# A change to a kernel

A Trainium2 kernel in raw Bass. Each change is traced through the code before it is run; then its result is given, and at the end why.

## The inputs

From the reference program:

~~~python
kernel_name = 'mk_decoder_postln_d1_seqx_r4_8a495b'
~~~

The reference program's inputs, by name, type and shape:

~~~text
x: float32 [4, 512, 256]
ctx_1024: float32 [4, 1601, 256]
L0_attn_in_proj_w: float32 [768, 256]
L0_attn_in_proj_b: float32 [768]
L0_attn_out_proj_w: float32 [256, 512]
L0_attn_out_proj_b: float32 [256]
L0_attn_dyn_w: float32 [240, 256]
L0_attn_dyn_b: float32 [240]
L0_xattn_w_q: float32 [256, 1024]
L0_xattn_w_kv: float32 [256, 2048]
L0_xattn_w_out: float32 [1024, 256]
L0_xattn_b_out: float32 [256]
L0_ffn_Wg: float32 [256, 8]
L0_ffn_W1: float32 [8, 256, 512]
L0_ffn_b1: float32 [8, 512]
L0_ffn_W2: float32 [8, 512, 256]
L0_ffn_b2: float32 [8, 256]
~~~

## The kernel

This version passes the check below. Parts that the changes do not touch are left out, as marked.

~~~python
from contextlib import ExitStack
import concourse.bass as bass
from concourse import mybir
P = 128
F32 = mybir.dt.float32
F32R = mybir.dt.float32r
U32 = mybir.dt.uint32
ALU = mybir.AluOpType
ACT = mybir.ActivationFunctionType
AX = mybir.AxisListType
B, N, E = 4, 512, 256
EC = E // P
NC = N // P
M = 1601
SH_, SD = 16, 16
TAPS, PAD_L = 15, 7
XH, XD = 16, 64
PAIRS = XH // 2
QUADS = XH // 4
MT = (M + P - 1) // P
M_LAST = M - (MT - 1) * P
CW = 402
KC0 = [0, CW, 2 * CW, M - CW]
NE, HID, TOPK = 8, 512, 2
HC = HID // P
QKV = 3 * E
DYN = SH_ * TAPS
ALLW = QKV + DYN
HALF = ALLW // 2
EPS = 1e-5
def sems(ctx, nc, names):
    return {n: ctx.enter_context(nc.semaphore(n)) for n in names.split()}
# ... lines 33 to 60 stand in the diff
        tap = sb("tap", [P, B, SH_, TAPS])
        tmx = sb("tmx", [P, B, SH_])
        tden = sb("tden", [P, B, SH_])
        cprod = sb("cprod", [P, B, E])
        csum = sb("csum", [P, 2, E])
        cat = sb("cat", [P, B, 2 * E])
        cat_hi = sb("cat_hi", [P, 2, 2 * E], F32R)
        cat_lo = sb("cat_lo", [P, 2, 2 * E], F32R)
# ... lines 69 to 75 left out
        ps_qkv = ctx.enter_context(nc.psum_tensor("ps_qkv", [P, 2, 512], F32))
        ps_cat = ctx.enter_context(nc.psum_tensor("ps_cat", [P, 512], F32))
        ps_q = ctx.enter_context(nc.psum_tensor("ps_q", [P, B, E], F32))
        ps_w = ctx.enter_context(nc.psum_tensor("ps_w", [P, 512], F32))
        wgt = ps_w[:, 0:B * B * SH_].rearrange("p (t i h) -> p t i h", t=B, i=B)
        mx, den = (ps_w[:, (B + j) * B * SH_:(B + j + 1) * B * SH_].rearrange("p (t h) -> p t h", t=B) for j in range(2))
        ps_out = ctx.enter_context(nc.psum_tensor("ps_out", [P, 512], F32))
        ps_x1 = ctx.enter_context(nc.psum_tensor("ps_x1", [P, 512], F32))
# ... lines 84 to 90 stand in the diff
        def run(steps, order):
            for c in range(NC + 2):
                for name in order.split():
                    step, d = steps[name[0]]
                    if (0 if d < 1 else 1) <= c + d < NC:
                        if len(name) > 1:
                            step(c + d, int(name[1:]))
                        else:
                            step(c + d)
        @block.sync
        def _(sp):
# ... lines 102 to 105 left out
            for c in range(NC):
# ... lines 107 to 111 left out
                if c == 0:
                    sp.dma_start(bias[:, 0:QKV], a["b_in"].broadcast_to([P, QKV])).then_inc(s["b_in"], 16)
                    sp.dma_start(bias[:, QKV:ALLW], a["b_dyn"].broadcast_to([P, DYN])).then_inc(s["b_in"], 16)
                    sp.dma_start(X[:], a["x"].rearrange("(t p) e -> p t e", p=P)).then_inc(s["res_in"], 16)
# ... lines 116 to 118 left out
            for n in range(NC * B):
                c, t = n // B, n % B
                sp.wait_ge(s["x1_hi_done"], n + 1)
                sp.dma_start(x1_hi[t][:, :, c * P:(c + 1) * P], x1s_hi[:, n % 2].bitcast(F32)).then_inc(x1_out[n % 2], 16)
                sp.wait_ge(s["x1_lo_done"], n + 1)
                sp.dma_start(x1_lo[t][:, :, c * P:(c + 1) * P], x1s_lo[:, n % 2].bitcast(F32)).then_inc(x1_out[n % 2], 16)
            for q in x1_out:
                sp.wait_ge(q, 16 * NC * B)
        @block.gpsimd
        def _(pool):
            pool.memset(ones[:], 1.0)
            pool.memset(neghalf[:], -0.5)
            pool.memset(ident[:], 0.0).then_inc(s["pstep"], 1)
            pool.wait_ge(s["pstep"], 1)
            nc.gpsimd.affine_select(out=ident[:], in_=ident[:], compare_op=ALU.not_equal, fill=1.0, base=0,
                                    pattern=[[-1, P]], channel_multiplier=1).then_inc(s["const_ready"], 1)
            def split_x(c):
                pool.wait_ge(s["x_hi_done"], c + 1)
                nc.gpsimd.tensor_tensor(xT_lo[:, c % 2], xT[:, c % 2], xT_hi[:, c % 2].bitcast(F32),
                                        ALU.subtract).then_inc(s["x_lo_done"], 1)
# ... lines 139 to 154 left out
            def deviation(c):
# ... lines 156 to 159 left out
                nc.gpsimd.tensor_scalar(shift[:], mv[:, :, 0], -1.0, None, ALU.mult).then_inc(s["shift_half"], 1)
                pool.wait_ge(s["rstd_done"], c + 1)
                pool.wait_ge(s["shift_half"], c + 1)
                nc.gpsimd.tensor_tensor(shift[:], shift[:], rstd[:], ALU.mult).then_inc(s["shift_done"], 1)
            split_x(0)
            split_x(1)
            for c in range(NC):
                logits = qkv[:, c % 2, :, QKV:ALLW].rearrange("p t (h k) -> p t h k", k=TAPS)
                pool.wait_ge(s["tap_max"], c + 1)
                for t in range(B):
                    ins = nc.gpsimd.tensor_tensor(tap[:, t], logits[:, t],
                                                  tmx[:, t].unsqueeze(2).broadcast_to([P, SH_, TAPS]), ALU.subtract)
                ins.then_inc(s["tap_sub"], 1)
                pool.wait_ge(s["tap_inv"], c + 1)
                for t in range(B):
                    ins = nc.gpsimd.tensor_tensor(tap[:, t], tap[:, t],
                                                  tden[:, t].unsqueeze(2).broadcast_to([P, SH_, TAPS]), ALU.mult)
                ins.then_inc(s["tap_w"], 1)
                pool.wait_ge(s["tap_w"], c + 1)
                for t in range(B):
                    conv(c, t)
                    if t == 1 and c + 2 < NC:
# ... lines 182 to 187 stand in the diff
            pe.wait_ge(s["fold_in"], 48)
            for kc in range(EC):
                for ec in range(EC):
                    ins = nc.tensor.matmul(ps_qkv[:, kc, 0:DYN], wv_nat[:, ec, kc * P:(kc + 1) * P], dynT[:, ec],
                                           start=ec == 0, stop=ec == EC - 1)
            ins.then_inc(s["fold_mm"], 1)
            pe.wait_ge(s["step"], 3)
            for ec in range(EC):
# ... lines 196 to 198 left out
            def project(c, t):
# ... lines 200 to 202 left out
                for h in range(2):
# ... lines 204 to 206 left out
                    else:
                        pe.wait_ge(s["qkv_ready"], 2 * (n - 1) + h + 1)
# ... lines 209 to 219 left out
                    nc.tensor.matmul(ps_qkv[:, h, 0:HALF], sel[:], bias2[:, h * HALF:(h + 1) * HALF],
                                     start=False, stop=True).then_inc(s["qkv_mm"], 1)
            def turn_cat(c, t):
# ... lines 223 to 233 left out
            def project_out(c, t):
# ... lines 235 to 239 left out
                need(pe, s["y_ready"], n)
                for q, (cc, ww) in enumerate(((cat_hi, wo_hi), (cat_lo, wo_hi), (cat_hi, wo_lo))):
                    for j in range(2 * EC):
                        ins = nc.tensor.matmul(ps_out[:, 0:E], cc[:, n % 2, j * P:(j + 1) * P], ww[:, j],
                                               start=q == 0 and j == 0, stop=False)
                nc.tensor.matmul(ps_out[:, 0:E], sel[:], bo2[:], start=False, stop=True).then_inc(s["out_mm"], 1)
            def turn_x1(c, t):
                n = B * c + t
                pe.wait_ge(s["x1_done"], n + 1)
                need(pe, s["x1_lo_done"], n)
                for k in range(EC):
# ... lines 251 to 260 stand in the diff
                act.wait_ge(x_in[c % 2], 16 * EC * (c // 2 + 1))
                if c >= 2:
                    act.wait_ge(s["qkv_mm"], 2 * B * (c - 1))
                nc.scalar.copy(xT_hi[:, c % 2], xT[:, c % 2]).then_inc(s["x_hi_done"], 1)
            def exp_taps(c):
                act.wait_ge(s["tap_sub"], c + 1)
                nc.scalar.activation(tap[:], tap[:], ACT.Exp).then_inc(s["tap_exp"], 1)
# ... lines 268 to 270 left out
            def high_cat(c, t):
                n = B * c + t
                act.wait_ge(s["cat_tr"], n + 1)
                need(act, s["out_mm"], n - 1)
                nc.scalar.copy(cat_hi[:, n % 2], ps_cat[:]).then_inc(s["cat_hi_done"], 1)
            def high_x1(c, t):
                n = B * c + t
                act.wait_ge(s["x1_tr"], n + 1)
                if n >= 2:
                    act.wait_ge(x1_out[n % 2], 32 * (n // 2))
                nc.scalar.copy(x1s_hi[:, n % 2], ps_x1[:, 0:E].rearrange("p (k n) -> p k n", k=EC))\
                    .then_inc(s["x1_hi_done"], 1)
            def take(c, t):
# ... lines 284 to 287 left out
                for h in range(2):
                    act.wait_ge(s["qkv_mm"], 2 * n + h + 1)
                    nc.scalar.copy(qkv[:, c % 2, t, h * HALF:(h + 1) * HALF], ps_qkv[:, h, 0:HALF])\
                        .then_inc(s["qkv_ready"], 1)
            def give_queries(c):
                act.wait_ge(s["qkv_ready"], 2 * B * (c + 1))
                need(act, s["q_used"], c)
                nc.scalar.copy(ps_q[:], qkv[:, c % 2, :, 0:E]).then_inc(s["q_ready"], 1)
            def normalise(c):
                act.wait_ge(s["shift_done"], c + 1)
# ... lines 298 to 303 stand in the diff
            act.wait_ge(s["fold_evac"], 1)
            nc.scalar.copy(w_hi[:, :, QKV:ALLW], w_raw[:, :, QKV:ALLW]).then_inc(s["w_hi_done"], 1)
            act.wait_ge(s["step"], 2)
            nc.scalar.copy(sel[:], sel_raw[:])
            act.wait_ge(s["fold_evac"], 2)
            nc.scalar.copy(bias2[:], bias[:]).then_inc(s["bias_hi"], 1)
            for t in range(B):
                take(0, t)
            give_queries(0)
            split_x(1)
            act.wait_ge(s["wo_in"], 16)
            nc.scalar.copy(wo_hi[:], wo_raw[:]).then_inc(s["w_hi_done"], 1)
# ... lines 316 to 323 stand in the diff
            def link(ins):
                done[0] += 1
                ins.then_inc(s["step"], 1)
                dve.wait_ge(s["step"], done[0])
            link(nc.vector.memset(sel_raw[:], 0.0))
            nc.vector.memset(sel_raw[0:1], 1.0)
            link(nc.vector.memset(sel_raw[32:33], 1.0))
# ... lines 331 to 336 left out
            nc.vector.tensor_copy(w_raw[:, :, QKV:ALLW], ps_qkv[:, :, 0:DYN]).then_inc(s["fold_evac"], 1)
# ... lines 338 to 341 left out
            for part, cols in enumerate((slice(0, QKV), slice(QKV, ALLW))):
                dve.wait_ge(s["w_hi_done"], part + 1)
                nc.vector.tensor_tensor(w_lo[:, :, cols], w_raw[:, :, cols], w_hi[:, :, cols].bitcast(F32),
                                        ALU.subtract).then_inc(s["w_lo_done"], 1)
# ... lines 346 to 358 left out
            def tap_maxima(c):
                dve.wait_ge(s["qkv_ready"], 2 * B * (c + 1))
                logits = qkv[:, c % 2, :, QKV:ALLW].rearrange("p t (h k) -> p t h k", k=TAPS)
                nc.vector.tensor_reduce(tmx[:], logits, AX.X, ALU.max).then_inc(s["tap_max"], 1)
            def attend(c, part):
                k, v = (qkv[:, c % 2, :, j * E:(j + 1) * E] for j in (1, 2))
                if part == 0:
                    need(dve, s["attn_done"], c)
                    dve.wait_ge(s["q_ready"], c + 1)
# ... lines 368 to 370 left out
                    ins.then_inc(s["q_used"], 1)
                    dve.wait_ge(s["q_used"], c + 1)
                elif part == 1:
# ... lines 374 to 376 left out
                    nc.vector.tensor_tensor(sc[:], sc[:], mx.unsqueeze(2).broadcast_to([P, B, B, SH_]),
                                            ALU.subtract).then_inc(s["score_sub"], 1)
# ... lines 379 to 401 left out
            def low_cat(c, t):
                n = B * c + t
                dve.wait_ge(s["cat_hi_done"], n + 1)
                nc.vector.tensor_tensor(cat_lo[:, n % 2], ps_cat[:], cat_hi[:, n % 2].bitcast(F32),
                                        ALU.subtract).then_inc(s["cat_lo_done"], 1)
            def residual(c, t):
# ... lines 408 to 410 left out
                elif t == 0:
                    dve.wait_ge(s["x1_done"], n)
                dve.wait_ge(s["out_mm"], n + 1)
                nc.vector.tensor_tensor(y[:, t], ps_out[:, 0:E], X[:, t * NC + c], ALU.add).then_inc(s["y_ready"], 1)
                dve.wait_ge(s["y_ready"], n + 1)
# ... lines 416 to 418 left out
            def statistics(c):
                for t in range(B):
                    ins = nc.vector.bn_aggr(mv[:, t], st[:, t])
                ins.then_inc(s["var_ready"], 1)
            def low_x1(c, t):
                n = B * c + t
                dve.wait_ge(s["x1_hi_done"], n + 1)
                if n >= 2:
# ... lines 427 to 441 stand in the diff
    return [[("MX", p, c, h, q) for h in range(2)] for c in range(4) for q in range(NC)]
# ... lines 443 to 457 stand in the diff
    def some(k):
        for _ in range(k):
            if maxima:
                steps.extend(maxima.pop(0))
    for t in range(MT):
        some(MX_BEFORE[t])
        steps.append(("S", p, t))
        some(MX_BEHIND[t])
        before, behind = more.get(t, ((), ()))
        steps.extend(before)
        if t % 2 == 1 and t >= 3:
            steps += [("PV", p, t - 3), ("PV", p, t - 2)]
        steps.extend(behind)
# ... lines 471 to 480 left out
        for t, (before, behind) in part.items():
# ... lines 482 to 484 left out
def one_round(first=False, batch_ends=False, last=False):
    own = {1: ([], [("K", 1, 2), ("K", 1, 3)])}
    loads = {0: ([], ([] if last else [("LDB",)]) + [("LDA",)]), 10: ([], [("WA",)])}
    if batch_ends:
        loads = join(loads, {0: ([], [("LDC",)]), 2: ([], [("X1",)]), 5: ([], [("CX", 0)]), 8: ([], [("CX", 1)])})
    tail = [("SH", 1)] + ([] if last else first_keys(0))
    steps = block(0, join(own, loads, {} if first else chain(1, 1)), maxima_of(1), tail)
# ... lines 492 to 499 left out
class Count:
    def __init__(self, before, steps, prev):
        self.before, self.here, self.prev, self.jobs, self.njobs = before, {}, prev, {}, 0
        self.prologue = not prev
        self.total = {}
        for st in steps:
            for k in self.keys(st, None):
                self.total[k] = self.total.get(k, 0) + 1
# ... lines 508 to 517 left out
    def start(self):
        self.njobs = 0
    def of(self, key):
        return self.before.get(key, 0) + self.here.get(key, 0)
    def slot(self):
        return self.njobs % RING
    def job(self, st):
        if st in self.jobs:
            slot, n = self.jobs[st]
            return slot, self.before.get("ring%d" % slot, 0) + n
        slot, n = self.prev[st]
        return slot, self.before.get("ring%d" % slot, 0) + n
# ... lines 530 to 536 left out
def walk(eng, handle):
    def run(i, steps, before, prev):
        n = Count(before, steps, prev)
        n.start()
        for st in steps:
            handle(i, n, st)
            n.take(st)
        return n
# ... lines 545 to 557 left out
    with eng.Fori(0, QUADS - 2) as j:
        run(QUADS * (B - 1) + 1 + j, inner, before(3 * (B - 1) + j, B - 1), left)
    run(QUADS * B - 1, one_round(last=True), before(3 * B - 1, B - 1), left)
WA_W = EC * (P + P + 2 * P) + 2 * E
WB_W = EC * 2 * P
class FirstLoads:
    def __init__(self, nc, ctx):
        self.ctx_raw, self.wa_raw, self.wb_raw = (
            ctx.enter_context(nc.sbuf_tensor(n, shape, F32))
            for n, shape in (("ctx_raw", [P, EC, M]), ("wa_raw", [P, WA_W]), ("wb_raw", [P, WB_W])))
        self.xbo = ctx.enter_context(nc.sbuf_tensor("xbo", [P, E], F32))
        self.sems = sems(ctx, nc, "ctx_in wa_in wb_in xbo_in")
    def start(self, sp, a):
        sp.dma_start(self.ctx_raw[:], a["ctxT"][0].rearrange("(k p) m -> p k m", p=P))\
            .then_inc(self.sems["ctx_in"], 16)
# ... lines 573 to 578 stand in the diff
    def __init__(self, nc, ctx):
        def sb(name, shape):
            return ctx.enter_context(nc.sbuf_tensor("ex_" + name, shape, F32, side="right"))
        self.raw = [sb(f"raw{u}", [P, WW]) for u in range(STG)]
        self.b1c, self.wg, self.b2_raw = sb("b1c", [P, NE, HC]), sb("wg", [P, EC, NE]), sb("b2_raw", [NE, E])
        self.sems = sems(ctx, nc, "raw_in0 raw_in1 small_in")
        self.raw_in = [self.sems[f"raw_in{u}"] for u in range(STG)]
    def load(self, sp, a, e):
        sp.dma_start(self.raw[e % STG][:], a["pack_e"][e][:, 0:WW]).then_inc(self.raw_in[e % STG], 16)
    def start(self, sp, a):
        sp.dma_start(self.wg[:], a["Wg"].rearrange("(k p) e -> p k e", p=P)).then_inc(self.sems["small_in"], 16)
        sp.dma_start(self.b2_raw[:], a["b2"]).then_inc(self.sems["small_in"], 16)
# ... lines 591 to 609 stand in the diff
        row_one = sb("row_one", [P, P], F32R)
        v = sb("v", [P, MT, 4 * XD])
        pexp = sb("pexp", [P, NPB, 2, N])
        total = [sb(f"total{p}", [P, 2, N]) for p in range(2)]
        parts = sb("parts", [P, 2, NC, 4])
        negmax = sb("negmax", [P, NC, P])
        pv_sb, sums, inv, att = (sb(x, [P, N]) for x in ("pv_sb", "sums", "inv", "att"))
        att_hi, att_lo = sb("att_hi", [P, N], F32R), sb("att_lo", [P, N], F32R)
        ps_s = ctx.enter_context(nc.psum_tensor("ps_s", [P, 2, 2, N], F32))
        ps_pv = ctx.enter_context(nc.psum_tensor("ps_pv", [P, N], F32))
        ps_ring = ctx.enter_context(nc.psum_tensor("ps_ring", [P, RING, 512], F32))
        s = sems(ctx, nc, "ones_set zero_set scores_ready exp_done pv_done add_done pv_copied att_ready "
                          "k_hi_done q_hi_done shift_ready x1_in ctx_hi_done ctx_lo_done "
                          "wa_hi_done wa_lo_done wb_hi_done wb_lo_done att_done att_hi_done bias_added filled0 filled1 filled2 "
                          "drained0 drained1 drained2 inv_ready")
        s.update(loads.sems)
        filled = [s[f"filled{r}"] for r in range(RING)]
        drained = [s[f"drained{r}"] for r in range(RING)]
# ... lines 628 to 651 left out
        def _(sp):
            def handle(i, n, st):
# ... lines 654 to 656 left out
                if kind == "LDC":
                    need(sp, s["ctx_lo_done"], n.of("CX"))
                    sp.dma_start(ctx_raw[:], a["ctxT"][bass.ds(next_batch(i), 1)]
                                 .rearrange("b (k p) m -> p (b k) m", p=P)).then_inc(s["ctx_in"], 16)
                elif kind == "LDA":
                    need(sp, s["wa_lo_done"], n.of("WA"))
                    sp.dma_start(wa_raw[:], a["pack_a"][bass.ds(pack_at(i), 1)].rearrange("b p w -> p (b w)"))\
                        .then_inc(s["wa_in"], 16)
                elif kind == "LDB":
                    need(sp, s["wb_lo_done"], n.of("WB"))
                    sp.dma_start(wb_raw[:], a["pack_b"][bass.ds(pack_at(i), 1)].rearrange("b p w -> p (b w)"))\
                        .then_inc(s["wb_in"], 16)
                elif kind == "X1":
                    if not n.prologue:
                        slot, c = n.job(("K", 1, 3))
                        sp.wait_ge(filled[slot], c)
# ... lines 673 to 679 stand in the diff
            def take_bank(n):
                r = n.slot()
                need(pe, drained[r], n.of("ring%d" % r))
                return r
            def project(out, terms):
                for q, (w, x) in enumerate(terms):
                    ins = nc.tensor.matmul(out, w, x, start=q == 0, stop=q == len(terms) - 1)
                return ins
            def handle(i, n, st):
                kind = st[0]
                if kind == "S":
                    p, t = st[1:]
                    if t == 0:
                        r, c = n.job(("SH", p))
                        pe.wait_ge(drained[r], c)
# ... lines 695 to 702 left out
                elif kind == "PV":
                    p, t = st[1:]
                    if t == 0:
                        need(pe, s["pv_copied"], n.of("COPY"))
                        if p == 0:
                            r, c = n.job(("V", MT - 1))
                            pe.wait_ge(drained[r], c)
                    pe.wait_ge(s["exp_done"], n.of("PV") + 1)
                    m, buf = rows(t), pexp_buffer(t)
                    for h in range(2):
                        at = (2 * p + h) * XD
                        ins = nc.tensor.matmul(ps_pv[half(h), :], v[0:m, t, at:at + XD], pexp[0:m, buf, h, :],
                                               start=t == 0, stop=t == MT - 1)
                    ins.then_inc(s["pv_done"], 1)
                elif kind == "K":
                    p, c = st[1:]
# ... lines 719 to 728 stand in the diff
                    project(ps_ring[:, r, 0:CW], terms).then_inc(filled[r], 1)
                elif kind == "Q":
                    p = st[1]
                    r = take_bank(n)
                    pe.wait_ge(s["x1_in"], 32 * n.of("X1"))
                    terms = [(w_kq(wh, p, 1, k), (xh if ch else xl)[:, k, :])
                             for wh, ch in ((1, 1), (0, 1), (1, 0)) for k in range(EC)]
                    project(ps_ring[:, r, :], terms).then_inc(filled[r], 1)
# ... lines 737 to 744 stand in the diff
                    nc.tensor.matmul(ps_ring[:, r, 0:CW], q_hi[p][half(h), q * P:(q + 1) * P],
                                     k_hi[p][half(h), KC0[c]:KC0[c] + CW], start=True, stop=True)\
                        .then_inc(filled[r], 1)
                elif kind == "SH":
                    r = take_bank(n)
                    pe.wait_ge(s["shift_ready"], 2 * (n.of("SH") + 1))
                    for q in range(NC):
                        ins = nc.tensor.matmul(ps_ring[:, r, q * P:(q + 1) * P], negmax[:, q, :], ident[:],
                                               start=True, stop=True)
                    ins.then_inc(filled[r], 1)
                elif kind == "V":
# ... lines 756 to 758 left out
                    terms = [((ctx_hi if ch else ctx_lo)[:, k, ms], w_a(wa_hi if wh else wa_lo, 2, k))
                             for wh, ch in ((1, 1), (0, 1), (1, 0)) for k in range(EC)]
                    project(ps_ring[0:m, r, 0:4 * XD], terms).then_inc(filled[r], 1)
# ... lines 762 to 769 left out
                elif kind == "OP":
# ... lines 771 to 773 left out
                    for q in range(2):
                        cs = slice((2 * j + q) * P, (2 * j + q + 1) * P)
                        terms = [(att_hi[:, cs], w_out(wa_hi, p)), (att_lo[:, cs], w_out(wa_hi, p)),
# ... lines 777 to 784 left out
        def _(act):
            def handle(i, n, st):
                kind = st[0]
                if kind == "S":
                    p, t = st[1:]
                    act.wait_ge(s["scores_ready"], n.of("S") + 1)
                    m, buf, prev = rows(t), pexp_buffer(t), user_before(p, t)
                    first = n.before.get("S", 0)
# ... lines 793 to 796 left out
                elif kind == "PV" and st[2] == MT - 1:
                    act.wait_ge(s["pv_done"], n.of("PV") + 1)
                    need(act, s["att_done"], n.of("R2"))
                    nc.scalar.copy(pv_sb[:], ps_pv[:]).then_inc(s["pv_copied"], 1)
                elif kind == "K":
# ... lines 802 to 804 left out
                    skip = 3 * CW - KC0[3] if c == 3 else 0
                    nc.scalar.copy(k_hi[p][:, KC0[c] + skip:KC0[c] + CW], ps_ring[:, r, skip:CW])\
                        .then_inc(s["k_hi_done"], 1)
                elif kind == "Q":
# ... lines 809 to 811 left out
                    nc.scalar.copy(q_hi[p][:], ps_ring[:, r, :]).then_inc(s["q_hi_done"], 1)
                elif kind == "RS":
# ... lines 814 to 816 left out
                    nc.scalar.copy(sums[:], ps_ring[:, r, :]).then_inc(drained[r], 1)
                elif kind == "R3":
                    act.wait_ge(s["att_done"], n.of("R3") + 1)
                    nc.scalar.copy(att_hi[:], att[:]).then_inc(s["att_hi_done"], 1)
                elif kind == "SH":
# ... lines 822 to 824 left out
                    nc.scalar.copy(q_neg[p][:], ps_ring[:, r, :]).then_inc(drained[r], 1)
                elif kind == "V":
# ... lines 827 to 829 left out
                    nc.scalar.copy(v[0:rows(t), t, :], ps_ring[0:rows(t), r, 0:4 * XD]).then_inc(drained[r], 1)
                elif kind == "CX":
                    k = st[1]
                    act.wait_ge(s["ctx_in"], 16 * n.of("LDC"))
# ... lines 834 to 836 left out
                    nc.scalar.copy(ctx_hi[:, k], ctx_raw[:, k]).then_inc(s["ctx_hi_done"], 1)
                elif kind == "WA":
                    act.wait_ge(s["wa_in"], 16 * n.of("LDA"))
                    nc.scalar.copy(wa_hi[:], wa_raw[:]).then_inc(s["wa_hi_done"], 1)
                elif kind == "WB":
                    act.wait_ge(s["wb_in"], 16 * n.of("LDB"))
                    nc.scalar.copy(wb_hi[:], wb_raw[:]).then_inc(s["wb_hi_done"], 1)
            walk(act, handle)
        def add(eng, engine, n, st):
# ... lines 846 to 849 left out
            first = pexp[0:m, b0] if t == 1 else total[p][0:m]
            engine.tensor_tensor(total[p][0:m], first, pexp[0:m, buf], ALU.add).then_inc(s["add_done"], 1)
# ... lines 852 to 854 left out
        def _(pool):
            def handle(i, n, st):
# ... lines 857 to 866 left out
                elif kind == "CX" and st[1] == 0:
                    k = st[1]
                    pool.wait_ge(s["ctx_hi_done"], n.of("CX") + 1)
                    nc.gpsimd.tensor_tensor(ctx_lo[:, k], ctx_raw[:, k], ctx_hi[:, k].bitcast(F32), ALU.subtract)\
                        .then_inc(s["ctx_lo_done"], 1)
                elif kind == "WA":
                    pool.wait_ge(s["wa_hi_done"], n.of("WA") + 1)
                    nc.gpsimd.tensor_tensor(wa_lo[:], wa_raw[:], wa_hi[:].bitcast(F32), ALU.subtract)\
                        .then_inc(s["wa_lo_done"], 1)
                elif kind == "WB":
                    pool.wait_ge(s["wb_hi_done"], n.of("WB") + 1)
                    nc.gpsimd.tensor_tensor(wb_lo[:], wb_raw[:], wb_hi[:].bitcast(F32), ALU.subtract)\
                        .then_inc(s["wb_lo_done"], 1)
            walk(pool, handle)
        @block.vector
        def _(dve):
# ... lines 883 to 889 left out
            def handle(i, n, st):
# ... lines 891 to 893 left out
                elif kind == "CX" and st[1] == 1:
                    dve.wait_ge(s["ctx_hi_done"], n.of("CX") + 1)
                    nc.vector.tensor_tensor(ctx_lo[:, 1], ctx_raw[:, 1], ctx_hi[:, 1].bitcast(F32), ALU.subtract)\
                        .then_inc(s["ctx_lo_done"], 1)
                elif kind == "K":
                    p, c = st[1:]
                    r = n.slot()
                    skip = 3 * CW - KC0[3] if c == 3 else 0
                    cols = slice(KC0[c] + skip, KC0[c] + CW)
                    dve.wait_ge(s["k_hi_done"], n.of("K") + 1)
                    nc.vector.tensor_tensor(k_lo[p][:, cols], ps_ring[:, r, skip:CW],
                                            k_hi[p][:, cols].bitcast(F32), ALU.subtract).then_inc(drained[r], 1)
                elif kind == "Q":
                    p = st[1]
                    r = n.slot()
                    dve.wait_ge(s["q_hi_done"], n.of("Q") + 1)
                    nc.vector.tensor_tensor(q_lo[p][:], ps_ring[:, r, :], q_hi[p][:].bitcast(F32), ALU.subtract)\
                        .then_inc(drained[r], 1)
                elif kind == "MX":
# ... lines 913 to 915 left out
                    nc.vector.tensor_reduce(parts[:, h, q, c:c + 1], ps_ring[:, r, 0:CW], AX.X, ALU.max)\
                        .then_inc(drained[r], 1)
                elif kind == "SH":
                    p = st[1]
                    r, c = n.job(("MX", p, 3, 1, NC - 1))
                    dve.wait_ge(drained[r], c)
# ... lines 922 to 924 left out
                elif kind == "R1":
                    if st[2] == 0:
                        r, c = n.job(("RS", st[1]))
                        dve.wait_ge(drained[r], c)
# ... lines 929 to 931 left out
                elif kind == "R2":
                    dve.wait_ge(s["inv_ready"], n.of("R1"))
                    dve.wait_ge(s["pv_copied"], n.of("R2") + 1)
# ... lines 935 to 940 left out
                elif kind == "OP":
# ... lines 942 to 947 left out
                    nc.vector.tensor_tensor(xs, ps_ring[:, r, :], xs, ALU.add).then_inc(drained[r], 1)
# ... lines 949 to 952 left out
def experts(nc, a, X, consts, ahead, out):
    ident, ones, neghalf = consts["ident"], consts["ones"], consts["neghalf"]
    T = B * NC
# ... lines 956 to 958 left out
    with ExitStack() as ctx:
        def sb(name, shape, dt=F32):
            return ctx.enter_context(nc.sbuf_tensor("ex_" + name, shape, dt))
        w_hi = sb("w_hi", [P, NE, WW], F32R)
        w_lo = sb("w_lo", [P, NE, WW], F32R)
# ... lines 964 to 979 left out
        run = sb("run", [P, NE, T])
# ... lines 981 to 985 left out
        place = sb("place", [P, T, NE])
# ... lines 987 to 1000 left out
        sel = sb("sel", [P, 2, P], F32R)
# ... lines 1002 to 1012 left out
        s = sems(ctx, nc, "w_hi_done lo_pool lo_dve var_ready rstd_half rstd_ready shift_half shift_ready x_done x2_out xT_tr "
# ... lines 1014 to 1033 left out
        def _(sp):
            for b in range(B):
                sp.wait_ge(s["x_done"], NC * (b + 1))
# ... lines 1037 to 1043 left out
            for b in range(B):
                for j in range(TOPK):
                    src = ybuf[j * B * N + b * N:j * B * N + (b + 1) * N].rearrange("(t p) e -> p t e", p=P)
                    sp.dma_start(back[:, j * T + NC * b:j * T + NC * (b + 1), :], src).then_inc(back_in[b], 16)
            for b in range(B):
                sp.wait_ge(s["fdone"], NC * (b + 1))
                sp.dma_start(out[b].rearrange("(t p) e -> p t e", p=P), X[:, tiles(b), :]).then_inc(s["stored"], 16)
            sp.wait_ge(s["stored"], 16 * B)
        @block.gpsimd
        def _(pool):
# ... lines 1054 to 1064 left out
            for b in range(B):
# ... lines 1066 to 1071 left out
                nc.gpsimd.tensor_scalar(shift[:, tiles(b)], mv[:, tiles(b), 0], -1.0, None, ALU.mult)\
                    .then_inc(s["shift_half"], 1)
                pool.wait_ge(s["rstd_ready"], b + 1)
                pool.wait_ge(s["shift_half"], b + 1)
# ... lines 1076 to 1105 left out
            def add_first(b):
                for t in range(NC * b, NC * (b + 1)):
                    pool.wait_ge(s["first_scaled"], t + 1)
                    nc.gpsimd.tensor_tensor(X[:, t], X[:, t], back[:, t], ALU.add).then_inc(s["first_added"], 1)
# ... lines 1110 to 1126 left out
        def _(pe):
            pe.wait_ge(ahead.sems["small_in"], 48)
# ... lines 1129 to 1167 left out
            def first_layer(q):
# ... lines 1169 to 1174 left out
                terms = [(x, w, k) for x, w in ((xb_hi, w_hi), (xb_lo, w_hi), (xb_hi, w_lo)) for k in range(EC)]
# ... lines 1176 to 1188 left out
            def second_layer(q):
# ... lines 1190 to 1193 left out
                terms = [(h, w, c) for h, w in ((h_hi, w_hi), (h_hi, w_lo), (h_lo, w_hi)) for c in range(HC)]
# ... lines 1195 to 1212 left out
        def _(act):
            act.wait_ge(s["zero_set"], 1)
            nc.scalar.copy(bx[:], zero[:, 0:1].broadcast_to([P, HID + E]))
            def take_weights(e):
                act.wait_ge(raw_in[e % STG], 16 * (e // STG + 1))
                nc.scalar.copy(w_hi[:, e], w_raw[e % STG][:]).then_inc(s["w_hi_done"], 1)
            def normalise(b, ready, sem):
# ... lines 1220 to 1223 left out
            def take_turned(b):
                for t in range(NC * b, NC * (b + 1)):
                    act.wait_ge(s["xT_tr"], t + 1)
                    need(act, s["gate_mm"], t - 1)
                    nc.scalar.copy(xT_f[:, t % 2].rearrange("p k n -> p (k n)"), ps_x[:, t % 2, 0:E]).then_inc(s["xT_act"], 1)
# ... lines 1229 to 1241 left out
            act.wait_ge(ahead.sems["small_in"], 48)
            nc.scalar.copy(bx[0:NE, HID:HID + E], b2_raw[:]).then_inc(s["b_hi_done"], 1)
            act.wait_ge(s["b1_tr"], 1)
            nc.scalar.copy(bx[0:NE, 0:HID], ps_y[0:NE, 1, :]).then_inc(s["b_hi_done"], 1)
            def take_x(q):
                act.wait_ge(s["xb_tr"], q + 1)
                need(act, s["h_mm"], q - 1)
                nc.scalar.copy(xb_hi[:, q % 2], ps_x[:, q % 2, 0:E]).then_inc(s["xb_hi_done"], 1)
                need(act, s["y_mm"], q - 1)
                nc.scalar.copy(sel[:, q % 2], pick[:, q:q + 1].bitcast(F32).broadcast_to([P, P])).then_inc(s["sel_done"], 1)
            def take_h(q):
                act.wait_ge(s["h_mm"], q + 1)
                need(act, s["h_tr"], q - 1)
                nc.scalar.copy(h_f[:, q % 2], ps_h[:, q % 2]).then_inc(s["h_copied"], 1)
# ... lines 1256 to 1279 left out
        def _(dve):
            done = [0]
            def link(ins):
                done[0] += 1
                ins.then_inc(s["step"], 1)
                dve.wait_ge(s["step"], done[0])
            nc.vector.memset(zero[:], 0.0).then_inc(s["zero_set"], 1)
            def statistics(t0, sem):
# ... lines 1288 to 1308 left out
            nc.vector.tensor_tensor(probs[:], logits, over_experts(gred[:]), ALU.subtract).then_inc(s["gate_sub"], 1)
# ... lines 1310 to 1388 left out
            nc.vector.tensor_tensor(bx[LO:LO + NE, 0:HID], ps_y[0:NE, 1, :], bx[0:NE, 0:HID].bitcast(F32),
                                    ALU.subtract).then_inc(s["b_ready"], 1)
            nc.vector.tensor_tensor(bx[LO:LO + NE, HID:HID + E], b2_raw[:], bx[0:NE, HID:HID + E].bitcast(F32),
                                    ALU.subtract).then_inc(s["b_ready"], 1)
# ... lines 1393 to 1418 left out
            for b in range(B):
                for t in range(NC * b, NC * (b + 1)):
                    dve.wait_ge(s["first_added"], t + 1)
                    ins = nc.vector.scalar_tensor_tensor(out=X[:, t], in0=back[:, T + t], scalar=norm[:, t, 1:2], in1=X[:, t],
                                                         op0=ALU.mult, op1=ALU.add)
                link(ins)
                statistics(NC * b, s["fvar"])
def build(nc, a, out):
    with ExitStack() as ctx:
        X = ctx.enter_context(nc.sbuf_tensor("X", [P, B * NC, E], F32))
        consts = {n: ctx.enter_context(nc.sbuf_tensor(n, [P, P], F32)) for n in ("ident", "ones", "neghalf")}
        x1_hi = nc.dram_tensor("x1_hi", [B, P, EC, N], F32, kind="Internal").ap()
# ... lines 1431 to 1439 stand in the diff
    f = {k: np.asarray(v) for k, v in i.items()}
    q, k = f["L0_xattn_w_q"], f["L0_xattn_w_kv"][:, :XH * XD]
    v, o = f["L0_xattn_w_kv"][:, XH * XD:], f["L0_xattn_w_out"]
    def cols(w, quad, pair=None):
        lo = quad * 4 * XD if pair is None else (quad * 2 + pair) * 2 * XD
        w = w[:, lo:lo + (4 if pair is None else 2) * XD]
        return w.reshape(EC, P, -1).transpose(1, 0, 2).reshape(P, -1)
# ... lines 1447 to 1449 left out
    pack_a = np.stack([np.concatenate([cols(k, n, 0), cols(q, n, 0), cols(v, n), rows(j, 0), rows(j, 1)], 1)
                       for j, n in enumerate(nxt)])
    pack_b = np.stack([np.concatenate([cols(k, n, 1), cols(q, n, 1)], 1) for n in nxt])
# ... lines 1453 to 1480 left out
~~~

## The check

Each version is built for the chip and then run in the instruction-level simulator with its race detector on. The run must end, and the outputs must be finite and agree with the reference within bounds. A version can fail by a data race, a semaphore race, a deadlock, NaN or inf, wrong values, a read of memory that it has not written, or a refusal by the build. The simulator fills memory that was never written with NaN and refuses most reads of bytes that still belong to an earlier tile. The race detector takes semaphore waits and drains, with what follows from them, as order. Queue order serves between TensorE's matmuls and transposes, except in the row-tile case below; on another engine it does not order a compute instruction's write after an earlier compute instruction's read, whatever the distance. It also counts as data races, when nothing orders them, two engines on one PSUM bank and 32-partition quadrant, reads included; two matmuls from different row tiles of one tiling mode into one bank and quadrant; and two Pool instructions in which different Q7 cores both read or both write the same 16 partitions, the cores being counted from each operand's start partition. A wait on an engine's compute instruction covers its earlier compute instructions. Most reads of SBUF or PSUM bytes last written under another tensor's name are refused, padding included.

## Change 1, to the kernel above

~~~diff
--- before.py
+++ after.py
@@ -33,28 +33,30 @@
 def need(eng, sem, value):
     if not isinstance(value, int) or value > 0:
         eng.wait_ge(sem, value)
-def self_attention(nc, a, X, consts, loads, x1_hi, x1_lo):
+def self_attention(nc, a, X, consts, loads, first, x1_hi, x1_lo):
     ident, ones, neghalf = consts["ident"], consts["ones"], consts["neghalf"]
     with ExitStack() as ctx:
         def sb(name, shape, dt=F32):
             return ctx.enter_context(nc.sbuf_tensor("sa_" + name, shape, dt))
         w_raw = sb("w_raw", [P, EC, ALLW])
-        w_hi = sb("w_hi", [P, EC, ALLW], F32R)
-        w_lo = sb("w_lo", [P, EC, ALLW], F32R)
         wv_nat = sb("wv_nat", [P, EC, E])
         dynT = sb("dynT", [P, EC, DYN])
         bv_col = sb("bv_col", [P, EC])
         bv_wide = sb("bv_wide", [P, EC, P])
         bias = sb("bias", [P, ALLW])
         wo_raw = sb("wo_raw", [P, 2 * EC, E])
-        wo_hi = sb("wo_hi", [P, 2 * EC, E], F32R)
-        wo_lo = sb("wo_lo", [P, 2 * EC, E], F32R)
         bo = sb("bo", [P, E])
-        sel_raw, sel = sb("sel_raw", [P, P]), sb("sel", [P, P], F32R)
-        bias2, bo2 = sb("bias2", [P, ALLW], F32R), sb("bo2", [P, E], F32R)
+        sel_raw = sb("sel_raw", [P, P])
         xT = sb("xT", [P, 2, EC, B, P])
         xT_hi = sb("xT_hi", [P, 2, EC, B, P], F32R)
         xT_lo = sb("xT_lo", [P, 2, EC, B, P], F32R)
+        w_hi = sb("w_hi", [P, EC, ALLW], F32R)
+        w_lo = sb("w_lo", [P, EC, ALLW], F32R)
+        bias2 = sb("bias2", [P, ALLW], F32R)
+        wo_hi = sb("wo_hi", [P, 2 * EC, E], F32R)
+        wo_lo = sb("wo_lo", [P, 2 * EC, E], F32R)
+        sel = sb("sel", [P, P], F32R)
+        bo2 = sb("bo2", [P, E], F32R)
         qkv = sb("qkv", [P, 2, B, ALLW])
         prod = sb("prod", [P, B, B * E])
         sc = sb("sc", [P, B, B, SH_])
@@ -84,7 +86,8 @@
         s = sems(ctx, nc, "fold_in w_in b_in wo_in res_in x_in0 x_in1 const_ready fold_mm fold_evac w_hi_done w_lo_done x_hi_done x_lo_done "
                           "qkv_mm qkv_ready score_sub score_exp tap_max tap_sub tap_exp tap_inv tap_w conv_step "
                           "conv_done attn_done cat_tr cat_hi_done cat_lo_done out_mm var_ready rstd_half rstd_done bias_hi bias_ready bo_ready "
-                          "q_ready q_used shift_half shift_done x1_done y_ready x1_tr x1_hi_done x1_lo_done x1_out0 x1_out1 step pstep")
+                          "q_ready q_used shift_half shift_done x1_done y_ready x1_tr x1_hi_done x1_lo_done x1_out0 x1_out1 step pstep "
+                          "first_hi first_lo key_mm key_hi key_lo")
         x_in = [s["x_in0"], s["x_in1"]]
         x1_out = [s["x1_out0"], s["x1_out1"]]
         block = ctx.enter_context(nc.Block())
@@ -182,6 +185,12 @@
                         split_x(c + 2)
                 if c >= 1:
                     deviation(c - 1)
+            for n, (lo, raw, hi) in enumerate(((first.wa_lo[:], loads.wa_raw[:], first.wa_hi[:]),
+                                               (first.ctx_lo[:, 0], loads.ctx_raw[:, 0], first.ctx_hi[:, 0]),
+                                               (first.ctx_lo[:, 1], loads.ctx_raw[:, 1], first.ctx_hi[:, 1]),
+                                               (first.wb_lo[:], loads.wb_raw[:], first.wb_hi[:]))):
+                pool.wait_ge(s["first_hi"], n + 1)
+                nc.gpsimd.tensor_tensor(lo, raw, hi.bitcast(F32), ALU.subtract).then_inc(s["first_lo"], 1)
             deviation(NC - 1)
         @block.tensor
         def _(pe):
@@ -251,10 +260,24 @@
                     ins = nc.tensor.transpose(ps_x1[:, k * P:(k + 1) * P], X[:, t * NC + c, k * P:(k + 1) * P],
                                               ident[:])
                 ins.then_inc(s["x1_tr"], 1)
-            steps = dict(P=(project, 1), C=(turn_cat, -1), O=(project_out, -1), X=(turn_x1, -2))
+            def first_key(c, j):
+                if c < NC - 1:
+                    return
+                pe.wait_ge(s["first_lo"], 3)
+                pe.wait_ge(s["qkv_ready"], 2 * NC * B)
+                need(pe, s["key_lo"], j - 1)
+                cols = slice(KC0[j], KC0[j] + CW)
+                terms = [(w, x, k) for w, x in ((first.wa_hi, first.ctx_hi), (first.wa_lo, first.ctx_hi),
+                                                (first.wa_hi, first.ctx_lo)) for k in range(EC)]
+                for q, (w, x, k) in enumerate(terms):
+                    ins = nc.tensor.matmul(ps_qkv[:, j % 2, 0:CW], w[:, k * P:(k + 1) * P], x[:, k, cols],
+                                           start=q == 0, stop=q == len(terms) - 1)
+                ins.then_inc(s["key_mm"], 1)
+            steps = dict(P=(project, 1), C=(turn_cat, -1), O=(project_out, -1), X=(turn_x1, -2), K=(first_key, -1),
+                         L=(first_key, -2))
             for t in range(B):
                 project(0, t)
-            run(steps, "C0 X0 C1 P0 X1 O0 C2 O1 P1 X2 C3 P2 O2 X3 P3 O3")
+            run(steps, "C0 X0 C1 P0 X1 O0 C2 O1 P1 L2 X2 C3 P2 O2 L3 X3 P3 O3 K0 K1")
         @block.scalar
         def _(act):
             def split_x(c):
@@ -298,6 +321,21 @@
                 for t in range(B):
                     nc.scalar.activation(X[:, t * NC + c], y[:, t], ACT.Identity, bias=shift[:, t:t + 1], scale=rstd[:, t:t + 1])\
                         .then_inc(s["x1_done"], 1)
+            firsts = ((first.wa_hi[:], loads.wa_raw[:], "wa_in"), (first.ctx_hi[:, 0], loads.ctx_raw[:, 0], "ctx_in"),
+                      (first.ctx_hi[:, 1], loads.ctx_raw[:, 1], "ctx_in"), (first.wb_hi[:], loads.wb_raw[:], "wb_in"))
+            def split_first(c, j):
+                if c < NC - 1:
+                    return
+                hi, raw, arrived = firsts[j]
+                act.wait_ge(s["qkv_mm"], 2 * NC * B)
+                act.wait_ge(loads.sems[arrived], 16)
+                nc.scalar.copy(hi, raw).then_inc(s["first_hi"], 1)
+            def high_key(c, j):
+                if c < NC - 1:
+                    return
+                skip = 3 * CW - KC0[3] if j == 3 else 0
+                act.wait_ge(s["key_mm"], j + 1)
+                nc.scalar.copy(first.k_hi[:, KC0[j] + skip:KC0[j] + CW], ps_qkv[:, j % 2, skip:CW]).then_inc(s["key_hi"], 1)
             act.wait_ge(s["w_in"], 16)
             nc.scalar.copy(w_hi[:, :, 0:QKV], w_raw[:, :, 0:QKV]).then_inc(s["w_hi_done"], 1)
             split_x(0)
@@ -316,8 +354,8 @@
             act.wait_ge(s["res_in"], 32)
             nc.scalar.copy(bo2[:], bo[:]).then_inc(s["bias_hi"], 1)
             steps = dict(P=(take, 1), C=(high_cat, -1), X=(high_x1, -2), T=(exp_taps, 0), E=(exp_scores, 0), S=(split_x, 2),
-                         Q=(give_queries, 1), N=(normalise, -1))
-            run(steps, "C0 X0 C1 T P0 E X1 C2 P1 X2 C3 S P2 X3 P3 Q N")
+                         Q=(give_queries, 1), N=(normalise, -1), D=(split_first, 0), K=(high_key, -1), L=(high_key, -2))
+            run(steps, "C0 X0 L1 C1 T P0 E X1 L2 C2 P1 D0 X2 L3 C3 S P2 D1 X3 P3 D2 Q K0 N D3")
         @block.vector
         def _(dve):
             done = [0]
@@ -427,15 +465,24 @@
                     dve.wait_ge(x1_out[n % 2], 32 * (n // 2))
                 nc.vector.tensor_tensor(x1s_lo[:, n % 2], ps_x1[:, 0:E].rearrange("p (k n) -> p k n", k=EC),
                                         x1s_hi[:, n % 2].bitcast(F32), ALU.subtract).then_inc(s["x1_lo_done"], 1)
+            def low_key(c, j):
+                if c < NC - 1:
+                    return
+                skip = 3 * CW - KC0[3] if j == 3 else 0
+                cols = slice(KC0[j] + skip, KC0[j] + CW)
+                dve.wait_ge(s["key_hi"], j + 1)
+                nc.vector.tensor_tensor(first.k_lo[:, cols], ps_qkv[:, j % 2, skip:CW], first.k_hi[:, cols].bitcast(F32),
+                                        ALU.subtract).then_inc(s["key_lo"], 1)
             steps = dict(W=(split_out, 0), A=(attend, 0), M=(tap_maxima, 1), C=(low_cat, -1), R=(residual, -1),
-                         V=(statistics, -1), X=(low_x1, -2))
+                         V=(statistics, -1), X=(low_x1, -2), K=(low_key, -1), L=(low_key, -2))
             tap_maxima(0)
-            run(steps, "A0 X0 C0 C1 A2 A1 X1 R0 C2 A3 W X2 R1 C3 X3 R2 A4 R3 V A5 M")
+            run(steps, "A0 X0 L1 C0 C1 A2 A1 X1 L2 R0 C2 A3 W X2 L3 R1 C3 X3 R2 A4 R3 V A5 M K0")
 RING = 3
 RING_JOBS = ("K", "Q", "MX", "SH", "V", "RS", "OP")
 NPB = 7
 MX_BEFORE = (0, 0, 1, 0, 0, 0, 0, 0, 0, 0, 1, 0, 1)
 MX_BEHIND = (1, 1, 1, 1, 1, 1, 1, 1, 1, 1, 1, 1, 1)
+VALUES_FIRST = 5
 def pexp_buffer(t):
     return NPB - 1 if t == MT - 1 else t % (NPB - 1)
 def maxima_of(p):
@@ -443,15 +490,12 @@
 def first_keys(p):
     return [("K", p, 0), ("Q", p), ("K", p, 1)]
 def first_round():
-    steps = [("LDC",), ("LDA",), ("LDB",), ("X1",), ("WA",), ("CX", 0), ("CX", 1), ("WB",)] + first_keys(0)
-    steps += [("K", 0, 2), ("K", 0, 3)]
+    steps = [("LDC",), ("LDA",), ("LDB",), ("X1",)] + [("V", t) for t in range(VALUES_FIRST)] + [("Q", 0)]
     todo = maxima_of(0)
-    for t in range(MT):
-        for _ in range(2 if t < len(todo) - MT else 1):
-            steps += todo.pop(0)
-        steps.append(("V", t))
-    for group in todo:
+    for n, group in enumerate(todo):
         steps += group
+        if n % 2 == 1 and VALUES_FIRST + n // 2 < MT:
+            steps.append(("V", VALUES_FIRST + n // 2))
     return steps + [("SH", 0)] + first_keys(1)
 def block(p, more, maxima, tail):
     steps = []
@@ -573,6 +617,14 @@
         sp.dma_start(self.xbo[:], a["b_xo"].broadcast_to([P, E])).then_inc(self.sems["xbo_in"], 16)
         sp.dma_start(self.wa_raw[:], a["pack_a"][QUADS - 1]).then_inc(self.sems["wa_in"], 16)
         sp.dma_start(self.wb_raw[:], a["pack_b"][QUADS - 1]).then_inc(self.sems["wb_in"], 16)
+class FirstOperands:
+    def __init__(self, nc, ctx, prefix):
+        def sb(name, shape):
+            return ctx.enter_context(nc.sbuf_tensor(prefix + name, shape, F32R))
+        self.ctx_hi, self.ctx_lo = sb("ctx_hi", [P, EC, M]), sb("ctx_lo", [P, EC, M])
+        self.wa_hi, self.wa_lo = sb("wa_hi", [P, WA_W]), sb("wa_lo", [P, WA_W])
+        self.wb_hi, self.wb_lo = sb("wb_hi", [P, WB_W]), sb("wb_lo", [P, WB_W])
+        self.k_hi, self.k_lo = sb("k_hi0", [P, M]), sb("k_lo0", [P, M])
 STG = 2
 WW = EC * HID + HC * E
 class Ahead:
@@ -591,19 +643,16 @@
         sp.dma_start(self.b1c[:], a["pack_e"][:, :, WW:].rearrange("e p c -> p e c")).then_inc(self.sems["small_in"], 16)
         for e in range(STG):
             self.load(sp, a, e)
-def cross_attention(nc, a, X, consts, loads, ahead, x1_hi, x1_lo):
+def cross_attention(nc, a, X, consts, loads, first, ahead, x1_hi, x1_lo):
     ctx_raw, wa_raw, wb_raw = loads.ctx_raw, loads.wa_raw, loads.wb_raw
     ident, ones = consts["ident"], consts["ones"]
     with ExitStack() as ctx:
         def sb(name, shape, dt=F32):
             return ctx.enter_context(nc.sbuf_tensor("xa_" + name, shape, dt))
-        ctx_hi = sb("ctx_hi", [P, EC, M], F32R)
-        ctx_lo = sb("ctx_lo", [P, EC, M], F32R)
-        wa_hi, wa_lo = sb("wa_hi", [P, WA_W], F32R), sb("wa_lo", [P, WA_W], F32R)
-        wb_hi, wb_lo = sb("wb_hi", [P, WB_W], F32R), sb("wb_lo", [P, WB_W], F32R)
+        FirstOperands(nc, ctx, "room_")
+        ctx_hi, ctx_lo, wa_hi, wa_lo, wb_hi, wb_lo = first.ctx_hi, first.ctx_lo, first.wa_hi, first.wa_lo, first.wb_hi, first.wb_lo
         xh, xl = sb("xh", [P, EC, N], F32R), sb("xl", [P, EC, N], F32R)
-        k_hi = [sb(f"k_hi{p}", [P, M], F32R) for p in range(2)]
-        k_lo = [sb(f"k_lo{p}", [P, M], F32R) for p in range(2)]
+        k_hi, k_lo = [first.k_hi, sb("k_hi1", [P, M], F32R)], [first.k_lo, sb("k_lo1", [P, M], F32R)]
         q_hi = [sb(f"q_hi{p}", [P, N], F32R) for p in range(2)]
         q_lo = [sb(f"q_lo{p}", [P, N], F32R) for p in range(2)]
         q_neg = [sb(f"q_neg{p}", [P, N], F32R) for p in range(2)]
@@ -673,7 +722,8 @@
                     for dst, src in ((xh, x1_hi), (xl, x1_lo)):
                         sp.dma_start(dst[:].bitcast(F32), src[bass.ds(next_batch(i), 1)]
                                      .rearrange("b p k n -> p (b k) n")).then_inc(s["x1_in"], 16)
-            ahead.start(sp, a)
+                    if n.prologue:
+                        ahead.start(sp, a)
             walk(sp, handle)
         @block.tensor
         def _(pe):
@@ -719,10 +769,10 @@
                     r = take_bank(n)
                     if c == 0:
                         if p == 0:
-                            pe.wait_ge(s["ctx_lo_done"], n.of("CX"))
-                            pe.wait_ge(s["wa_lo_done"], n.of("WA"))
+                            need(pe, s["ctx_lo_done"], n.of("CX"))
+                            need(pe, s["wa_lo_done"], n.of("WA"))
                         else:
-                            pe.wait_ge(s["wb_lo_done"], n.of("WB"))
+                            need(pe, s["wb_lo_done"], n.of("WB"))
                     cols = slice(KC0[c], KC0[c] + CW)
                     terms = [(w_kq(wh, p, 0, k), (ctx_hi if ch else ctx_lo)[:, k, cols])
                              for wh, ch in ((1, 1), (0, 1), (1, 0)) for k in range(EC)]
@@ -737,8 +787,9 @@
                 elif kind == "MX":
                     p, c, h, q = st[1:]
                     r = take_bank(n)
-                    kr, kc = n.job(("K", p, c))
-                    pe.wait_ge(drained[kr], kc)
+                    if not n.prologue:
+                        kr, kc = n.job(("K", p, c))
+                        pe.wait_ge(drained[kr], kc)
                     if c == 0:
                         qr, qc = n.job(("Q", p))
                         pe.wait_ge(drained[qr], qc)
@@ -1431,9 +1482,11 @@
         x1_lo = nc.dram_tensor("x1_lo", [B, P, EC, N], F32, kind="Internal").ap()
         with ExitStack() as early:
             loads = FirstLoads(nc, early)
-            self_attention(nc, a, X, consts, loads, x1_hi, x1_lo)
+            with ExitStack() as place:
+                first = FirstOperands(nc, place, "first_")
+            self_attention(nc, a, X, consts, loads, first, x1_hi, x1_lo)
             ahead = Ahead(nc, ctx)
-            cross_attention(nc, a, X, consts, loads, ahead, x1_hi, x1_lo)
+            cross_attention(nc, a, X, consts, loads, first, ahead, x1_hi, x1_lo)
         experts(nc, a, X, consts, ahead, out)
 def layout(i):
     import numpy as np
~~~

### Trace

1. The hunks in order.
- `self_attention` takes `first`; the `sa_` allocations are reordered, F32R tiles `xT_hi … bo2` now contiguous.
- New semaphores `first_hi first_lo key_mm key_hi key_lo`.
- Pool: four subtractions write `first.wa_lo`, `ctx_lo[:,0]`, `ctx_lo[:,1]`, `wb_lo`.
- PE: `first_key` writes `ps_qkv[:, j % 2, 0:CW]`; steps K, L.
- ACT: `split_first` writes the `_hi` operands; `high_key` writes `first.k_hi`.
- DVE: `low_key` writes `first.k_lo`.
- `first_round` loses WA, CX, WB and all K(0,·); V moves forward.
- `FirstOperands`: eight F32R tensors.
- `cross_attention`: `room_` placeholder, operands taken from `first`.
- `ahead.start` moves behind the prologue X1.
- `need` replaces waits in K; MX skips its K wait in the prologue.
- `build`: `first` is allocated inside `place` and freed before `self_attention`.

2. Addresses. `place` closes at once, so do the `sa_` tensors sit on the bytes of `first`? With stack-like allocation they do. Words per partition for `first`: ctx_hi 0–3202, ctx_lo –6404, wa_hi (WA_W = 2·512+512 = 1536) –7940, wa_lo –9476, wb_hi –9988, wb_lo –10500, k_hi –12101, k_lo –13702.
For `sa_` (ALLW = 768+240 = 1008): w_raw 0–2016, wv_nat –2528, dynT –3008, bv_col –3010, bv_wide –3266, bias –4274, wo_raw –5298, bo –5554, sel_raw –5682, xT –7730, xT_hi –9778, xT_lo –11826, w_hi –13842, w_lo –15858, then bias2, wo_hi. Alignment padding shifts these slightly; the margin at the end is 140 words. `first` ends inside w_hi, so `wo_hi`, `sel`, `bo2`, still read in the last rounds, lie outside.

3. Overlaps: ctx_hi over w_raw … bv_wide; ctx_lo over bv_wide, bias, wo_raw, bo, sel_raw, xT slot 0 (5682–6706); wa_hi over xT (both slots) and the start of xT_hi; wa_lo over xT_hi; wb_hi over xT_hi and xT_lo; wb_lo over xT_lo; k_hi over xT_lo and w_hi; k_lo over w_hi. Each new write needs order after the last old access.

4. Schedule under `run`, c = 0…5, NC = 4. D (d=0) is skipped at c=0 and acts only at c=3. K (d=−1) acts at c=4, L (d=−2) at c=5. PE: K0, K1 at c=4, then L2, L3 at c=5. ACT: D0–D3 at c=3, K0 at c=4, L1–L3 at c=5. DVE: K0 at c=4, L1–L3 at c=5. P (d=1) ends at c=2 with chunk 3, so `qkv_mm` reaches 2·4·4 = 32 in round 2.

5. ACT D0 writes wa_hi after `wait_ge(qkv_mm, 32)`. Last readers of xT: ACT `split_x(3)` and Pool `split_x(3)`. PE's projection of chunk 3 reads xT_hi and xT_lo of that chunk, so it must have waited on `x_lo_done`, which followed `x_hi_done`. That wait is in left-out lines 200–219. Through it, `qkv_mm` ≥ 32 covers both readers, the xT DMAs (`x_in` waits) and every PE read of xT_hi. `loads.sems["wa_in"]` ≥ 16 covers wa_raw.

6. ACT D1, D2 write ctx_hi over w_raw, wv_nat, dynT, bv_*. ACT read w_raw before `w_hi_done`; DVE read it before `w_lo_done`; PE's projections consume w_lo. The fold matmuls precede the projections on PE, and a wait on a later PE instruction covers them. All fall under `qkv_mm` ≥ 32. D3 writes wb_hi over xT_hi/xT_lo, same wait.

7. Pool writes wait `first_hi` ≥ n+1, inheriting `qkv_mm` ≥ 32. wa_lo and wb_lo close there. ctx_lo covers bias, sel_raw, wo_raw, bo. bias and sel_raw feed bias2 and sel, used in each projection's last matmul. Are the wo_raw and bo readers ordered? ACT's copies come before its `first_hi` increment, so covered. DVE's `split_out` (W, d=0) is left out; it produces wo_lo and probably bo2's low part, which `project_out(0, ·)` needs at PE c=1. PE's c=2 projections follow, so `qkv_mm` ≥ 32 covers DVE reads that `project_out` waited for. Whether W touches wo_raw after c=1 is not printed.

8. `ps_qkv` reuse. K0 waits `qkv_ready` ≥ 32, the last ACT `take` read. j=0 bank 0, j=1 bank 1; `need(key_lo, j-1)` is −1 and 0, skipped. j=2 waits `key_lo` ≥ 1: DVE's read of bank 0, which waited `key_hi` ≥ 1, so ACT's read too. j=3 waits `key_lo` ≥ 2 for bank 1. ACT waits `key_mm` j+1, DVE `key_hi` j+1, so three engines take each bank in turn. `[P, 2, 512]` fp32 gives one bank per slice; 402 ≤ 512 columns; `start` on q=0.

9. Operands of `first_key`. `first_lo` ≥ 3 covers wa_lo and both ctx_lo halves, and through `first_hi` the hi parts. `w[:, k*P:(k+1)*P]` is pair 0's key block: `cols(k, n, 0)` comes first in `pack_a`, EC·128 wide. All F32R, the dtype of the replaced K step. k columns: 0–402, –804, –1206; KC0[3] = 1199, skip = 7, columns 1206–1601. Fully written, no overlap. The k_hi/k_lo writes over xT_lo and w_hi follow `key_mm`, later on PE than all projections.

10. Deadlock? ACT at c=3: D0's own waits need only PE round 2 and the `wa_in` load. D2 comes after X3, C3, which need PE round 3; PE round 3 has no K. Pool's subtractions come after loop c=3 with `deviation(2)`, before `deviation(3)`; the fourth waits `first_hi` ≥ 4, D3 after N(2), which needs `shift_done` 3 from `deviation(2)`, already issued. At c=4 PE K0 follows O3(3) and needs only `first_lo` ≥ 3. ACT K0 precedes N(3); N(3) needs `deviation(3)`, needing D3 (done) and DVE V(3), which precedes DVE K0. At c=5: DVE X0, L1, X1, L2, X2, L3, X3; ACT X0, L1, X1, L2, X2, L3, X3; PE X0, X1, L2, X2, L3, X3. PE L2 needs DVE K0 (c=4); PE X1 needs DVE X0; ACT L2 needs PE L2; PE X2 needs DVE X1; PE L3 needs DVE L1. No cycle forms.

11. Cross-attention. `room_` reserves the same range and is never accessed; reads stay under the `first_` names that wrote the bytes. Prologue V, Q, MX read operands written in the previous block; the existing code already carries `ident` and X across that boundary with no printed wait. V count: 5 first, then n = 1,3,…,15 of 16 groups give V5…V12, all 13. With no prologue WA/CX/WB, `n.of` and the semaphores both start lower by the same count; `need` skips zero. The first LDA and LDB skip their waits and overwrite raw tiles last read in the earlier block. K(1,0) in the prologue reads wb, written by D3 and Pool. Lines 545–557 (`before`, `left`) and ACT's `filled` waits in V and CX are left out. `first_keys(1)` is unchanged, so `prev` jobs for K(1,·) remain. `ahead.start` runs once, on the prologue's single X1. Total space is unchanged: the same tensors, and `first` aliases.

12. No fault is found in the printed lines. The riskiest new access is Pool's write of `first.ctx_lo` over wo_raw, bo and xT; `pool.wait_ge(s["first_hi"], n + 1)` together with `act.wait_ge(s["qkv_mm"], 2 * NC * B)` closes it. The residual risk is a data race from an aliasing offset or a left-out reader. The forecast is a pass.

Verdict before the run: it passes the check (chance of passing: 77 in 100).

### Result

The version passed the check. It also gave the right result on a Trainium2 chip.

## Why change 1 passed

A near version read memory that it had not written, or went out of bounds:

~~~text
RuntimeError: Attempt to read data for sbuf tensor xa_ctx_hi (id: 64) accessed memory that's potentially conflicting with
  - first_ctx_hi (line 623, 
~~~

From that version to this one:

~~~diff
--- before.py
+++ after.py
@@ -644,5 +644,5 @@
         for e in range(STG):
             self.load(sp, a, e)
-def cross_attention(nc, a, X, consts, loads, ahead, x1_hi, x1_lo):
+def cross_attention(nc, a, X, consts, loads, first, ahead, x1_hi, x1_lo):
     ctx_raw, wa_raw, wb_raw = loads.ctx_raw, loads.wa_raw, loads.wb_raw
     ident, ones = consts["ident"], consts["ones"]
@@ -650,5 +650,5 @@
         def sb(name, shape, dt=F32):
             return ctx.enter_context(nc.sbuf_tensor("xa_" + name, shape, dt))
-        first = FirstOperands(nc, ctx, "xa_")
+        FirstOperands(nc, ctx, "room_")
         ctx_hi, ctx_lo, wa_hi, wa_lo, wb_hi, wb_lo = first.ctx_hi, first.ctx_lo, first.wa_hi, first.wa_lo, first.wb_hi, first.wb_lo
         xh, xl = sb("xh", [P, EC, N], F32R), sb("xl", [P, EC, N], F32R)
@@ -1487,5 +1487,5 @@
             self_attention(nc, a, X, consts, loads, first, x1_hi, x1_lo)
             ahead = Ahead(nc, ctx)
-            cross_attention(nc, a, X, consts, loads, ahead, x1_hi, x1_lo)
+            cross_attention(nc, a, X, consts, loads, first, ahead, x1_hi, x1_lo)
         experts(nc, a, X, consts, ahead, out)
 def layout(i):
~~~

`first` is allocated inside `place`, released, and its bytes are reused by the `sa_` tensors. Self-attention writes the hi and lo operands and pair 0's keys there under the `first_` names. The change also removes WA, CX, WB and K(0,·) from `first_round`, so nothing in cross-attention rewrites those operands before the prologue's V steps read `ctx_hi`.

The deciding rule is stated in the check and enforced in the message: most reads of bytes last written under another tensor's name are refused, and this one was. The near version ran `first = FirstOperands(nc, ctx, "xa_")`, so it read `xa_ctx_hi`, a name nobody had written, over bytes last written as `first_ctx_hi`. The message names that pair. This version passes `first` into `cross_attention` and calls `FirstOperands(nc, ctx, "room_")` only to reserve the range, so reader and writer share one name and later `xa_` tiles stay off those bytes.

With matching addresses the near version's bytes would likely have been the intended ones on a chip (not run).

The overwrites of `sa_` bytes are ordered by `qkv_mm` ≥ 32, which ACT waits for in `take` and again in `split_first`, and which Pool inherits through `first_hi`. This version also gave the right result on a chip.

The trace in hindsight. Step 11 decided it: reads stay under the `first_` names while `room_` is never accessed. Step 4's "is skipped at c=0" is false: for d=0 the lower bound in `run` is 0, so D is called in round 0 too, and `if c < NC - 1` makes it return in rounds 0 to 2; that it acts only at c=3 is right. In step 8, "`need(key_lo, j-1)` is −1 and 0, skipped" is right, but step 10's "K0 follows O3(3) and needs only `first_lo` ≥ 3" omits `qkv_ready` ≥ 32, already met in round 2. The address sums recount correctly (13702 against 13842, margin 140 words). Step 2 guessed stack-like allocation; the near version's message shows that the released bytes of `first_ctx_hi` were given out again, to `xa_ctx_hi`, but prints no address of an `sa_` tensor. Steps 5, 7 and 11 rested on left-out waits and on block-boundary order. The pass settles, for the checker, the doubts about W reading wo_raw and about aliasing offsets.

To carry over. When operands are produced in one phase on borrowed SBUF bytes and consumed in the next, check that the consumer reads through the handle that wrote them, with any new allocation serving only to hold the space. Also check that each early write waits on a semaphore covering the last readers of the tensors it overlays.
